# Two-layer graph message passing with residual and layer normalisation

A Trainium2 kernel in raw Bass, and a series of changes to it. Each change is traced through the code, then its result is given.

The first phase walks 196 groups of 512 node rows, four groups per pass. Each of its 49 passes also handles one edge group: it gathers source and destination rows, forms a running segment mean, and stores first-layer rows in `h_tab`. The second phase, `edge_passes`, walks the 49 edge groups again, computes the second and third layers with residual and normalisation, and scatters rows into `out`. TensorE multiplies operands split into high and low parts, ScalarE makes the activations and the high parts except `b1_hi`, VectorE makes the low parts, sums and statistics, and Pool issues the indirect DMAs. Many buffers alternate by parity, and counted semaphores order every handover between engines.

## The inputs

The reference program's inputs, by name, type and shape:

~~~text
x: float32 [100000, 256]
src: int32 [25000]
dst: int32 [25000]
L0_gnn_W1_l: float32 [256, 256]
L0_gnn_b1: float32 [256]
L0_gnn_W1_r: float32 [256, 256]
L0_gnn_W2_l: float32 [256, 256]
L0_gnn_b2: float32 [256]
L0_gnn_W2_r: float32 [256, 256]
L0_gnn_W3: float32 [256, 256]
L0_gnn_b3: float32 [256]
~~~

## The kernel

This version passes the check below. Parts that the changes do not touch are left out, as marked.

~~~python
from contextlib import ExitStack
import concourse.bass as bass
from concourse import mybir
P = 128
S = 4
G = S * P
U = 4
EPS = 1e-5
FAR = 1 << 20
def build(nc, x, src, dst, W1_l, b1, W1_r, W2_l, b2, W2_r, W3, b3, out):
    f32, f32r, i32 = mybir.dt.float32, mybir.dt.float32r, mybir.dt.int32
    ALU, ACT = mybir.AluOpType, mybir.ActivationFunctionType
    N, D = x.shape
    E = src.shape[0]
    K = D // P
    NG = -(-N // G)
    NI = NG // U
    NE = -(-E // G)
    EP = NE * G
    NT = EP // P
    Q = EP // 256
    QF, QR = E // 256, E % 256
    assert NG == NI * U and NE == NI and NT == 2 * Q and N < FAR and QF == Q - 1 and D == 256
    HALF = NE
    MIDDLE = HALF // 2
    PEEL = 5
    X1R, X2R, X3, X1L, X2L = range(5)
    with ExitStack() as ctx:
        def sb(name, shape, dt=f32):
            return ctx.enter_context(nc.sbuf_tensor(name, shape, dt))
        def pb(name):
            return ctx.enter_context(nc.psum_tensor(name, [P, K, G], f32))
        def sem(name):
            return ctx.enter_context(nc.semaphore(name))
        h_tab = nc.dram_tensor("h_tab", [2 * EP, D], f32, kind="Internal").ap()
        xdb_tab = nc.dram_tensor("xdb_tab", [EP, D], f32, kind="Internal").ap()
        slot_tab = nc.dram_tensor("slot_tab", [N, 1], i32, kind="Internal").ap()
        seg_tab = nc.dram_tensor("seg_tab", [NE, 2, G], f32, kind="Internal").ap()
        ident = sb("ident", [P, P])
        w_raw = sb("w_raw", [P, 5, K, D])
        w_hi = sb("w_hi", [P, 5, K, D], f32r)
        w_lo = sb("w_lo", [P, 5, K, D], f32r)
        bias = sb("bias", [P, 2, K])
        b1_row = sb("b1_row", [P, D])
        b3_row = sb("b3_row", [P, D])
        b1_hi = sb("b1_hi", [P, K, 2], f32r)
        b1_lo = sb("b1_lo", [P, K, 2], f32r)
        bias_c = sb("bias_c", [P, K])
        eps = sb("eps", [P, 1])
        xn = sb("xn", [P, U, S, D])
        xb = sb("xb", [P, 2, S, D])
        xt_hi = sb("xt_hi", [P, 2, K, G], f32r)
        xt_lo = sb("xt_lo", [P, 2, K, G], f32r)
        h_full = sb("h_full", [P, 2, K, G])
        h_hi = sb("h_hi", [P, 3, K, G], f32r)
        h_lo = sb("h_lo", [P, 3, K, G], f32r)
        y = sb("y", [P, 2, S, D])
        o = sb("o", [P, 2, S, D])
        stats = sb("stats", [P, S, 6])
        mv = sb("mv", [P, 2, S, 2])
        sd = sb("sd", [P, 2, S])
        rs = sb("rs", [P, 2, S])
        nb = sb("nb", [P, 2, S])
        xe = sb("xe", [P, 2, S, D])
        xe_hi = sb("xe_hi", [P, 2, K, G], f32r)
        xe_lo = sb("xe_lo", [P, 2, K, G], f32r)
        seg = sb("seg", [P, 2, G])
        run = sb("run", [P, K, G])
        mean = sb("mean", [P, K, G])
        mean_hi = sb("mean_hi", [P, K, G], f32r)
        mean_lo = sb("mean_lo", [P, K, G], f32r)
        src_h = sb("src_h", [P, S, D])
        dst_h = sb("dst_h", [P, S, D])
        xdb = sb("xdb", [P, S, D])
        idx = sb("idx", [P, 3, NT], i32)
        own = sb("own", [P, NT], i32)
        base = sb("base", [P, NT], i32)
        slots = sb("slots", [P, NT], i32)
        h_row = sb("h_row", [P, NT], i32)
        e_stage = sb("e_stage", [P, 2, S], i32)
        t_stage = sb("t_stage", [P, 3, S], i32)
        c_stage = sb("c_stage", [P, 2, 2, S], i32)
        pair = [pb(f"pair{n}") for n in range(4)]
        pre = h_full[:, :, :, :].rearrange("p a k g -> p (a k g)")
        e_int = pre[0:Q, 0:1024].bitcast(i32).rearrange("p (a j) -> p a j", a=4)
        fill = pre[:, 1024:1824].bitcast(i32)
        e_f = y[:, :, :, :].rearrange("p a s d -> p (a s) d")[:, 0:4]
        p_src, p_dst, p_prev, p_next = (e_f[0:Q, n] for n in range(4))
        e_w = y[:, :, :, :].rearrange("p a s d -> p (a s) d")
        same, seg_last, count, whole = (e_w[0:Q, n] for n in range(4, 8))
        e_idx = o[:, :, :, :].rearrange("p a s d -> p (a s) d")[:, 0:3]
# ... lines 92 to 127 left out
        def after(eng, s, value):
            if not (isinstance(value, int) and value <= 0):
                eng.wait_ge(s, value)
        def rows(t, g):
            first = min(g * G, N - G) if isinstance(g, int) else g * G
            return t[bass.ds(first, G), :].rearrange("(p s) d -> p s d", s=S)
        def slots_of(t, j, start=0):
            first = j * G + start
            return t[bass.ds(first, G), :].rearrange("(s p) d -> p s d", p=P)
        def passes(eng, body):
            body(0, True, False)
            with eng.Fori(1, NI - 1) as i:
                body(i, False, False)
            body(NI - 1, False, True)
        def edge_passes(eng, step):
            for j in range(PEEL):
                step(j, j % 2, 2)
            with eng.Fori(0, (NE - PEEL - 2) // 4) as m:
                for n in range(4):
                    step(m * 4 + (PEEL + n), (PEEL + n) % 2, 2)
            for j in range(PEEL + (NE - PEEL - 2) // 4 * 4, NE):
                step(j, j % 2, min(NE - 1 - j, 2))
        def slot_use(j, parity, n=16):
            return n * ((j - parity) // 2 + 1) if isinstance(j, int) else (j - parity + 2) * (n // 2)
        def seg_of(b):
            return (seg[:, :, :].rearrange("p a g -> p (a g)"), src_h[:, :, :].rearrange("p s d -> p (s d)"))[b]
        block = ctx.enter_context(nc.Block())
        @block.sync
        def _(sp):
            sp.dma_start(xn[:, 0], rows(x, 0)).then_inc(x_in[0], 16)
            for n, w in enumerate((W1_r, W2_r, W3, W1_l, W2_l)):
                if n == 3:
# ... lines 160 to 176 left out
            def store(g, b):
                sp.wait_ge(o_ok, g + 1)
                sp.dma_start(rows(out, g), o[:, b]).then_inc(y_out[b], 16)
            def edge_store(i, u):
                if u == 0:
                    sp.wait_ge(xdb_ok, i + 1)
                    sp.dma_start(slots_of(xdb_tab, i), xdb[:, :, :]).then_inc(xdb_out, 16)
                if u == 2:
                    sp.wait_ge(src_ok, i + 1)
                    sp.dma_start(slots_of(h_tab, i, EP), src_h[:, :, :]).then_inc(src_out, 16)
                if u == 3:
                    sp.wait_ge(dst_ok, i + 1)
                    sp.dma_start(slots_of(h_tab, i), dst_h[:, :, :]).then_inc(dst_out, 16)
# ... lines 190 to 222 left out
            def load(j, b):
                after(sp, c_hd_ps, (j - 1) * K)
                sp.dma_start(xn[:, 2 + b], slots_of(h_tab, j)).then_inc(c_hd_in[b], 16)
                after(sp, c_mean_ok, j - 1)
                sp.dma_start(seg_of(b), seg_tab[bass.ds(j, 1), :, :].rearrange("j a g -> j (a g)").to_broadcast([P, 2 * G]))\
                    .then_inc(c_seg_in[b], 16)
            def load_x(j, b):
                after(sp, c_y_ok, j - 1)
                sp.dma_start(xb[:, b], slots_of(xdb_tab, j)).then_inc(c_xb_in[b], 16)
# ... lines 232 to 238 left out
            def step(j, b, left):
                if left > 1:
                    load(j + 2, b)
                if left:
                    load_x(j + 1, 1 - b)
            edge_passes(sp, step)
        @block.gpsimd
        def _(pool):
            staged = pool.alloc_register("staged")
            pool.reg_mov(staged, 1)
            def wait_staged():
                pool.wait_ge(stage_ok, pool.snap(staged, min_val=1, max_val=10 * NE))
                pool.reg_add(staged, staged, 1)
# ... lines 252 to 269 left out
            def gather(i, kind, ps, landed):
                after(pool, landed, 16 * S * i)
                after(pool, ps, i * K)
                if kind == 1:
                    after(pool, xdb_ok, i)
                nc.gpsimd.tensor_copy(e_stage[:, kind], idx[:, kind, bass.ds(i * S, S)]).then_inc(stage_ok, 1)
                wait_staged()
                for s in range(S):
                    nc.gpsimd.indirect_dma_start(
                        out=xe[:, kind, s], out_offset=None, in_=x,
                        in_offset=bass.IndirectOffsetOnAxis(ap=e_stage[:, kind, s:s + 1], axis=0)).then_inc(landed, 16)
            def note_slots(n):
                after(pool, tab_out, 16 * S * n)
                nc.gpsimd.tensor_copy(t_stage[:, 0], idx[:, 2, bass.ds(n * S, S)])
                nc.gpsimd.tensor_copy(t_stage[:, 1], own[:, bass.ds(n * S, S)]).then_inc(stage_ok, 1)
                wait_staged()
                for s in range(S):
                    nc.gpsimd.indirect_dma_start(
                        out=slot_tab, out_offset=bass.IndirectOffsetOnAxis(ap=t_stage[:, 0, s:s + 1], axis=0),
                        in_=t_stage[:, 1, s:s + 1], in_offset=None, bounds_check=N - 1, oob_is_err=False).then_inc(tab_out, 16)
            def keep_slots(m):
                pool.wait_ge(slot_in, 16 * S * (m + 1))
                nc.gpsimd.tensor_copy(slots[:, bass.ds(m * S, S)], t_stage[:, 2]).then_inc(slots_ok, 1)
            def look_up(m):
                if isinstance(m, int) and m == 0:
                    pool.wait_ge(tab_out, 16 * S * NE)
                else:
                    keep_slots(m - 1)
                after(pool, slots_ok, m)
                nc.gpsimd.tensor_copy(t_stage[:, 0], idx[:, 0, bass.ds(m * S, S)]).then_inc(stage_ok, 1)
                wait_staged()
                for s in range(S):
                    nc.gpsimd.indirect_dma_start(
                        out=t_stage[:, 2, s:s + 1], out_offset=None, in_=slot_tab,
                        in_offset=bass.IndirectOffsetOnAxis(ap=t_stage[:, 0, s:s + 1], axis=0)).then_inc(slot_in, 16)
            def batch(i, half, phase):
                if phase == 0 or (phase == 1 and half == 0):
                    note_slots(i * 2 + half)
                else:
                    look_up(i * 2 + half - HALF)
            def body(i, first, last, phase):
                for u in range(U):
# ... lines 312 to 315 left out
                    nc.gpsimd.tensor_tensor(xb[:, b], xn[:, u],
                                            b3_row[:, :].unsqueeze(1).to_broadcast([P, S, D]), ALU.add).then_inc(xb_ok, 1)
                    if last and u == 2:
                        keep_slots(NE - 1)
                    if u == 0:
                        pool.wait_ge(xd_in, 16 * S * (i + 1))
                        after(pool, xdb_out, 16 * i)
                        nc.gpsimd.tensor_tensor(xdb[:, :, :], xe[:, 1],
                                                b3_row[:, :].unsqueeze(1).to_broadcast([P, S, D]), ALU.add).then_inc(xdb_ok, 1)
                        batch(i, 0, phase)
                    if u == 1 and not last:
# ... lines 327 to 340 left out
                body(i, False, False, 2)
            body(NI - 1, False, True, 2)
            pool.wait_ge(row_ok, 1)
            pool.wait_ge(src_out, 16 * NE)
            pool.wait_ge(dst_out, 16 * NE)
            pool.wait_ge(xt_ps, NG * K)
            def fetch(j, b):
                after(pool, c_hs_in[b], 0 if isinstance(j, int) and j < 2 else slot_use(j - 2, b, 16 * S))
                after(pool, c_hs_ps, (j - 1) * K)
                nc.gpsimd.tensor_copy(c_stage[:, b, 0], h_row[:, bass.ds(j * S, S)]).then_inc(stage_ok, 1)
                wait_staged()
                for s in range(S):
                    nc.gpsimd.indirect_dma_start(
                        out=xn[:, b, s], out_offset=None, in_=h_tab,
                        in_offset=bass.IndirectOffsetOnAxis(ap=c_stage[:, b, 0, s:s + 1], axis=0)).then_inc(c_hs_in[b], 16)
            def scatter(j, b):
                after(pool, c_out[b], 0 if isinstance(j, int) and j < 2 else slot_use(j - 2, b, 16 * S))
                nc.gpsimd.tensor_copy(c_stage[:, b, 1], idx[:, 2, bass.ds(j * S, S)]).then_inc(stage_ok, 1)
                wait_staged()
                pool.wait_ge(c_o_ok, pool.snap(scattered, min_val=1, max_val=NE))
                pool.reg_add(scattered, scattered, 1)
                for s in range(S):
                    nc.gpsimd.indirect_dma_start(
                        out=out, out_offset=bass.IndirectOffsetOnAxis(ap=c_stage[:, b, 1, s:s + 1], axis=0),
                        in_=o[:, b, s], in_offset=None, bounds_check=N - 1, oob_is_err=False).then_inc(c_out[b], 16)
            scattered = pool.alloc_register("scattered")
            pool.reg_mov(scattered, 1)
            fetch(0, 0)
            fetch(1, 1)
            for b in range(2):
                pool.wait_ge(y_out[b], 16 * (NG // 2))
            def step(j, b, left):
                if left > 1:
                    fetch(j + 2, b)
                if not (isinstance(j, int) and j < 4):
                    scatter(j - 4, b)
                if not left:
                    for n in range(j - 3, j + 1):
                        scatter(n, n % 2)
            edge_passes(pool, step)
            pool.wait_ge(stage_ok, pool.snap(staged) - 1)
            pool.wait_ge(c_o_ok, pool.snap(scattered) - 1)
            pool.wait_ge(c_out[0], 16 * S * (NE // 2 + 1))
            pool.wait_ge(c_out[1], 16 * S * (NE // 2))
        @block.scalar
        def _(act):
            act.wait_ge(cleared, 1)
            FULL = QF * 256
            act.dma_start(e_int[0:QF, 0], src[0:FULL].rearrange("(q j) -> q j", j=256)).then_inc(e_in, 16)
            act.dma_start(e_int[QF:Q, 0, 0:QR], src[FULL:E].rearrange("(a j) -> a j", a=1)).then_inc(e_in, 16)
            act.dma_start(e_int[0:QF, 1], dst[0:FULL].rearrange("(q j) -> q j", j=256)).then_inc(e_in, 16)
# ... lines 392 to 397 left out
            act.wait_ge(w_in, 80)
            nc.scalar.copy(w_hi[:, :, :, :], w_raw[:, :, :, :]).then_inc(w_hi_ok, 1)
            def high_x(g, b, ps):
                act.wait_ge(xt_ps, (g + 1) * K)
                nc.scalar.copy(xt_hi[:, b], ps[:, :, :]).then_inc(xhi_ok, 1)
            def high_h(g, n, h, ps):
                for k in range(K):
                    act.wait_ge(l_ps[n], g * K + k + 1)
                    after(act, hlo_ok[n], g)
                    nc.scalar.activation(h_full[:, n, k], ps[:, k], ACT.Relu, bias=bias[:, n, k:k + 1]).then_inc(hf_ok[n], 1)
                act.wait_ge(hf_ok[n], (g + 1) * K)
                nc.scalar.copy(h_hi[:, h], h_full[:, n]).then_inc(hhi_ok[n], 1)
            def deviation(g, b):
                act.wait_ge(mv_ok, g + 1)
                nc.scalar.activation(sd[:, b], mv[:, b, :, 1], ACT.Sqrt, bias=eps[:, :]).then_inc(sd_ok, 1)
            def normalise(g, b):
                act.wait_ge(nb_ok, g + 1)
                after(act, y_out[b], 8 * (g - b))
                for s in range(S):
                    ins = nc.scalar.activation(o[:, b, s], y[:, b, s], ACT.Identity, bias=nb[:, b, s:s + 1], scale=rs[:, b, s:s + 1])
                ins.then_inc(o_ok, 1)
            def edges(i, u, ps):
                if u == 0:
                    act.wait_ge(xs_ps, (i + 1) * K)
                    nc.scalar.copy(xe_hi[:, 0], ps[:, :, :]).then_inc(xshi_ok, 1)
                if u == 1:
                    act.wait_ge(xd_ps, (i + 1) * K)
                    nc.scalar.copy(xe_hi[:, 1], ps[:, :, :]).then_inc(xdhi_ok, 1)
                if u == 2:
                    act.wait_ge(mean_ok, i + 1)
                    nc.scalar.copy(mean_hi[:, :, :], mean[:, :, :]).then_inc(mhi_ok, 1)
            high_x(0, 0, pair[2])
            act.wait_ge(b_in, 96)
# ... lines 431 to 435 left out
            def body(i, first, last):
                for u in range(U):
                    g = i * U + u
                    if not (last and u >= 2):
                        high_x(g + 2, u % 2, pair[u])
                    if not (first and u < 2):
                        deviation(g - 2, u % 2)
                    if not (last and u == 3):
                        high_h(g + 1, 0, (u + 1) % 2, pair[(u + 1) % 4])
                    edges(i, u, pair[(u + 2) % 4])
                    if not (first and u < 2):
                        normalise(g - 2, u % 2)
                    high_h(g, 1, 2, pair[u])
                if last:
                    for n in (NG - 2, NG - 1):
                        deviation(n, n % 2)
                        normalise(n, n % 2)
            passes(act, body)
            def dst_high(j, b):
                act.wait_ge(c_hd_ps, (j + 1) * K)
                nc.scalar.copy(xe_hi[:, b], pair[1][:, :, :]).then_inc(c_hdhi_ok, 1)
            def mean_high(j, b):
                act.wait_ge(c_mean_ok, j + 1)
                nc.scalar.copy(xt_hi[:, b], mean[:, :, :]).then_inc(c_mhi_ok, 1)
            def second(j, k):
                after(act, c_hlo_ok, j)
                act.wait_ge(c_l2_ps, j * K + k + 1)
                nc.scalar.activation(h_full[:, 1, k], pair[2][:, k], ACT.Relu, bias=bias_c[:, k:k + 1]).then_inc(c_hf_ok, 1)
            def second_high(j, b):
                act.wait_ge(c_hf_ok, (j + 1) * K)
                nc.scalar.copy(h_hi[:, b], h_full[:, 1]).then_inc(c_hhi_ok, 1)
            def deviation_edges(j, b):
                act.wait_ge(c_mv_ok, j + 1)
                nc.scalar.activation(sd[:, b], mv[:, b, :, 1], ACT.Sqrt, bias=eps[:, :]).then_inc(c_sd_ok, 1)
            def finish_edges(j, b):
                after(act, c_out[b], 0 if isinstance(j, int) and j < 2 else slot_use(j - 2, b, 16 * S))
                act.wait_ge(c_nb_ok, j + 1)
                for s in range(S):
                    ins = nc.scalar.activation(o[:, b, s], y[:, b, s], ACT.Identity, bias=nb[:, b, s:s + 1], scale=rs[:, b, s:s + 1])
                ins.then_inc(c_o_ok, 1)
            act.wait_ge(dst_out, 16 * NE)
            act.wait_ge(hlo_ok[1], NG)
            dst_high(0, 0)
            mean_high(0, 0)
            act.wait_ge(bias_ok, 1)
            def step(j, b, left):
                if left:
                    dst_high(j + 1, 1 - b)
                if isinstance(j, int) and j == 0:
                    for n in range(2):
                        act.wait_ge(y_out[n], 16 * (NG // 2))
                if not (isinstance(j, int) and j < 3):
                    finish_edges(j - 3, 1 - b)
                second(j, 0)
                if left:
                    mean_high(j + 1, 1 - b)
                second(j, 1)
                second_high(j, b)
                if not (isinstance(j, int) and j < 2):
                    deviation_edges(j - 2, b)
                if not left:
                    finish_edges(j - 2, b)
                    for n, c in ((j - 1, 1 - b), (j, b)):
                        deviation_edges(n, c)
                        finish_edges(n, c)
            edge_passes(act, step)
        @block.vector
        def _(dve):
            done = [0]
            def link(ins):
                done[0] += 1
                ins.then_inc(prep, 1)
                dve.wait_ge(prep, done[0])
            dve.wait_ge(cleared, 5)
# ... lines 510 to 525 left out
            for n in range(3):
                for h in range(2):
                    c = (2 * n + h) * P
                    nc.vector.tensor_copy(idx[:, n, h:NT:2], pair[1][:, c // G, c % G:c % G + Q]).then_inc(idx_ok, 1)
            dve.wait_ge(turned_pre, 2)
            link(nc.vector.tensor_copy(rows3[0:1, 0:2], pair[3][0:1, 0, 0:256].rearrange("p (n c) -> p n c", n=2)))
            link(nc.vector.tensor_tensor_scan(rows3[0:1, 2, 0:Q], rows3[0:1, 1, 0:Q], rows3[0:1, 0, 0:Q], 0.0, ALU.mult, ALU.add))
            link(nc.vector.tensor_copy(tr[0:1, 2, 1:Q], rows3[0:1, 2, 0:Q - 1]))
            assert done[0] == PREP_CARRY
            dve.wait_ge(w_hi_ok, 1)
            nc.vector.tensor_tensor(w_lo[:, X1R], w_raw[:, X1R], w_hi[:, X1R].bitcast(f32), ALU.subtract).then_inc(w_ok, 1)
            def low_x(g, b, ps):
                dve.wait_ge(xhi_ok, g + 1)
                nc.vector.tensor_tensor(xt_lo[:, b], ps[:, :, :], xt_hi[:, b].bitcast(f32), ALU.subtract).then_inc(xlo_ok, 1)
            def low_h(g, n, h):
                dve.wait_ge(hhi_ok[n], g + 1)
                nc.vector.tensor_tensor(h_lo[:, h], h_full[:, n], h_hi[:, h].bitcast(f32), ALU.subtract).then_inc(hlo_ok[n], 1)
            low_x(0, 0, pair[2])
            nc.vector.tensor_tensor(w_lo[:, X1R + 1:], w_raw[:, X1R + 1:], w_hi[:, X1R + 1:].bitcast(f32), ALU.subtract).then_inc(w_ok, 1)
            dve.wait_ge(turned_pre, 3)
            link(nc.vector.tensor_copy(rows3[:, 1, 0:1], pair[3][:, 0, 0:1]))
            link(nc.vector.scalar_tensor_tensor(count, whole, rows3[0:Q, 1, 0:1], count, ALU.mult, ALU.add))
            link(nc.vector.reciprocal(rdeg[0:Q, :], count))
            assert done[0] == PREP_RDEG
            dve.wait_ge(cleared, 7)
            low_h(0, 0, 0)
            dve.wait_ge(b_in, 96)
            nc.vector.tensor_scalar(b1_row[:, :], b1_row[:, :], -1.0, None, ALU.mult).then_inc(b1_ok, 1)
            nc.vector.tensor_copy(b1_hi[:, :, :], bias[:, 0].unsqueeze(2).to_broadcast([P, K, 2])).then_inc(b1_ok, 1)
            dve.wait_ge(b1_ok, 2)
            nc.vector.tensor_tensor(b1_lo[:, :, :], bias[:, 0].unsqueeze(2).to_broadcast([P, K, 2]), b1_hi[:, :, :].bitcast(f32),
                                    ALU.subtract).then_inc(b1_ok, 1)
            low_x(1, 1, pair[3])
            def residual(g, b, l3, y_s, ps):
                dve.wait_ge(l3, (g + 1) * K)
                nc.vector.tensor_tensor(y[:, b].rearrange("p s d -> p (s d)"), ps[:, :, :].rearrange("p k g -> p (k g)"),
                                        xb[:, b].rearrange("p s d -> p (s d)"), ALU.add).then_inc(y_s, 1)
            def moments(g, b, y_s, stats_s, mv_s):
                sums(g, b, y_s, stats_s)
                averages(g, b, stats_s, mv_s)
            def sums(g, b, y_s, stats_s):
                dve.wait_ge(y_s, g + 1)
                for s in range(S):
                    ins = nc.vector.bn_stats(stats[:, s], y[:, b, s])
                ins.then_inc(stats_s, 1)
            def averages(g, b, stats_s, mv_s):
                dve.wait_ge(w_hi_ok, 1)
                dve.wait_ge(stats_s, g + 1)
                aggregate(b, mv_s)
            def aggregate(b, mv_s):
                for s in range(S):
                    ins = nc.vector.bn_aggr(mv[:, b, s], stats[:, s])
                ins.then_inc(mv_s, 1)
            def factors(g, b, sd_s, rs_s, nb_s):
                dve.wait_ge(sd_s, g + 1)
                nc.vector.reciprocal(rs[:, b], sd[:, b]).then_inc(rs_s, 1)
                dve.wait_ge(rs_s, g + 1)
                nc.vector.scalar_tensor_tensor(nb[:, b], mv[:, b, :, 0], -1.0, rs[:, b], ALU.mult, ALU.mult).then_inc(nb_s, 1)
            def residual_rows(g, b, ps):
                dve.wait_ge(xb_ok, g + 1)
                after(dve, o_ok, g - 1)
                residual(g, b, l3_ps, y_ok, ps)
            def moments_rows(g, b):
                moments(g, b, y_ok, stats_ok, mv_ok)
            def factors_rows(g, b):
                factors(g, b, sd_ok, rs_ok, nb_ok)
            def edges(i, u, ps):
                if u == 0:
                    dve.wait_ge(xshi_ok, i + 1)
                    nc.vector.tensor_tensor(xe_lo[:, 0], ps[:, :, :], xe_hi[:, 0].bitcast(f32), ALU.subtract).then_inc(xs_ok, 1)
                    dve.wait_ge(seg_in, 16 * (i + 1))
                    for k in range(K):
                        after(dve, run_ok, (i - 1) * K + k + 1)
                        nc.vector.tensor_tensor_scan(run[:, k], seg[:, 0], ps[:, k], run[:, k, G - 1:G], ALU.mult, ALU.add)\
                            .then_inc(run_ok, 1)
                if u == 1:
                    dve.wait_ge(xdhi_ok, i + 1)
                    nc.vector.tensor_tensor(xe_lo[:, 1], ps[:, :, :], xe_hi[:, 1].bitcast(f32), ALU.subtract).then_inc(xd_ok, 1)
                    dve.wait_ge(run_ok, (i + 1) * K)
                    nc.vector.tensor_tensor(mean[:, :, :], run[:, :, :], seg[:, 1:2].to_broadcast([P, K, G]), ALU.mult).then_inc(mean_ok, 1)
                if u == 2:
                    after(dve, src_out, 16 * i)
                    dve.wait_ge(src_ps, (i + 1) * K)
                    nc.vector.tensor_tensor(src_h[:, :, :], ps[:, :, :].rearrange("p k (s d) -> p (k s) d", s=2),
                                            b1_row[:, :].unsqueeze(1).to_broadcast([P, S, D]), ALU.max).then_inc(src_ok, 1)
                    dve.wait_ge(mhi_ok, i + 1)
                    nc.vector.tensor_tensor(mean_lo[:, :, :], mean[:, :, :], mean_hi[:, :, :].bitcast(f32), ALU.subtract).then_inc(mlo_ok, 1)
                if u == 3:
                    after(dve, dst_out, 16 * i)
                    dve.wait_ge(dst_ps, (i + 1) * K)
                    nc.vector.tensor_tensor(dst_h[:, :, :], ps[:, :, :].rearrange("p k (s d) -> p (k s) d", s=2),
                                            b1_row[:, :].unsqueeze(1).to_broadcast([P, S, D]), ALU.max).then_inc(dst_ok, 1)
            def body(i, first, last):
                for u in range(U):
# ... lines 620 to 623 left out
                        factors_rows(g - 2, u % 2)
                    if not (last and u == 3):
                        low_h(g + 1, 0, (u + 1) % 2)
                    edges(i, u, pair[(u + 2) % 4])
                    if first and u == 1:
                        dve.wait_ge(seg_out, 64)
                    if not (first and u == 0):
                        residual_rows(g - 1, (u + 1) % 2, pair[(u + 3) % 4])
                        moments_rows(g - 1, (u + 1) % 2)
                    low_h(g, 1, 2)
                    if last and u == 2:
                        dve.wait_ge(slots_ok, NE)
                        nc.vector.tensor_tensor(h_row[:, :], slots[:, :], base[:, :], ALU.min).then_inc(row_ok, 1)
                if last:
                    factors_rows(NG - 2, 0)
                    residual_rows(NG - 1, 1, pair[3])
                    moments_rows(NG - 1, 1)
                    factors_rows(NG - 1, 1)
            passes(dve, body)
            nc.vector.memset(run[:, :, G - 1:G], 0.0).then_inc(c_run_ok, K)
            def scan(j, b):
                dve.wait_ge(c_seg_in[b], slot_use(j, b))
                for k in range(K):
                    dve.wait_ge(c_hs_ps, j * K + k + 1)
                    dve.wait_ge(c_run_ok, j * K + k + 1)
                    nc.vector.tensor_tensor_scan(run[:, k], seg_of(b)[:, 0:G], pair[0][:, k], run[:, k, G - 1:G], ALU.mult, ALU.add)\
                        .then_inc(c_run_ok, 1)
            def means(j, b):
                dve.wait_ge(c_run_ok, (j + 2) * K)
                after(dve, c_mhi_ok, j)
                nc.vector.tensor_tensor(mean[:, :, :], run[:, :, :], seg_of(b)[:, G:2 * G].unsqueeze(1).to_broadcast([P, K, G]), ALU.mult)\
                    .then_inc(c_mean_ok, 1)
            def low_dst(j, b):
                dve.wait_ge(c_hdhi_ok, j + 1)
                nc.vector.tensor_tensor(xe_lo[:, b], pair[1][:, :, :], xe_hi[:, b].bitcast(f32), ALU.subtract).then_inc(c_hdlo_ok, 1)
            def mean_low(j, b):
                dve.wait_ge(c_mhi_ok, j + 1)
                nc.vector.tensor_tensor(xt_lo[:, b], mean[:, :, :], xt_hi[:, b].bitcast(f32), ALU.subtract).then_inc(c_mlo_ok, 1)
            def low_second(j, b):
                dve.wait_ge(c_hhi_ok, j + 1)
                nc.vector.tensor_tensor(h_lo[:, b], h_full[:, 1], h_hi[:, b].bitcast(f32), ALU.subtract).then_inc(c_hlo_ok, 1)
            def residual_edges(j, b):
                dve.wait_ge(c_xb_in[b], slot_use(j, b))
                after(dve, c_o_ok, j - 1)
                residual(j, b, c_l3_ps, c_y_ok, pair[3])
            def averages_edges(j, b):
                averages(j, b, c_stats_ok, c_mv_ok)
            def factors_edges(j, b):
                factors(j, b, c_sd_ok, c_rs_ok, c_nb_ok)
            scan(0, 0)
# ... lines 674 to 679 left out
            dve.wait_ge(o_ok, NG)
            def step(j, b, left):
                early = isinstance(j, int) and j < 2
                if not early:
                    residual_edges(j - 2, b)
                if not (isinstance(j, int) and j < 3):
                    factors_edges(j - 3, 1 - b)
                if left:
                    scan(j + 1, 1 - b)
                    low_dst(j + 1, 1 - b)
                    means(j + 1, 1 - b)
                if not early:
                    sums(j - 2, b, c_y_ok, c_stats_ok)
                if left:
                    mean_low(j + 1, 1 - b)
                if not early:
                    averages_edges(j - 2, b)
                low_second(j, b)
                if not left:
                    factors_edges(j - 2, b)
                    for n, c in ((j - 1, 1 - b), (j, b)):
                        residual_edges(n, c)
                        sums(n, c, c_y_ok, c_stats_ok)
                        averages_edges(n, c)
                        factors_edges(n, c)
            edge_passes(dve, step)
        @block.tensor
        def _(pe):
            def turn(ps, rows_of, k):
                for s in range(S):
                    ins = nc.tensor.transpose(ps[:, k, s * P:(s + 1) * P], rows_of[:, s, k * P:(k + 1) * P], ident[:, :])
                return ins
            def columns(parts, ps, m):
                first = True
                for w, hi, lo in parts:
                    for k in range(K):
                        for wx, a in ((w_hi, hi), (w_lo, hi), (w_hi, lo)):
                            end = k == K - 1 and a is lo and w == parts[-1][0]
                            ins = nc.tensor.matmul(ps[:, m], wx[:, w, k, m * P:(m + 1) * P], a[:, k], start=first, stop=end)
                            first = False
                return ins
            def by_rows(parts, ps, s):
                first = True
                for w, hi, lo in parts:
                    for k in range(K):
                        for a, wx in ((hi, w_hi), (hi, w_lo), (lo, w_hi)):
                            end = k == K - 1 and a is lo and w == parts[-1][0]
                            ins = nc.tensor.matmul(ps[:, s // 2, s % 2 * D:(s % 2 + 1) * D], a[:, k, s * P:(s + 1) * P],
                                                   wx[:, w, k], start=first, stop=end)
                            first = False
                return ins
            def turn_rows(i, u, ps):
                pe.wait_ge(x_in[u], 16 * (i + 1))
                for k in range(K):
                    turn(ps, xn[:, u], k).then_inc(xt_ps, 1)
            def first_layer(b, ps):
                for m in range(K):
                    columns([(X1R, xt_hi[:, b], xt_lo[:, b])], ps, m).then_inc(l_ps[0], 1)
            def second_layer(h, ps):
                for m in range(K):
                    columns([(X2R, h_hi[:, h], h_lo[:, h])], ps, m).then_inc(l_ps[1], 1)
            def third_layer(g, ps):
                pe.wait_ge(hlo_ok[1], g + 1)
                for s in range(S):
                    ins = by_rows([(X3, h_hi[:, 2], h_lo[:, 2])], ps, s)
                    if s % 2:
                        ins.then_inc(l3_ps, 1)
            pe.wait_ge(cleared, 3)
            turn_rows(0, 0, pair[2])
            pe.wait_ge(cleared, 5)
            pe.wait_ge(prep, PREP_IDX)
            for c in range(6):
                ins = nc.tensor.transpose(pair[1][:, c // S, c % S * P:(c % S + 1) * P], e_idx[:, c // 2, c % 2 * P:(c % 2 + 1) * P], ident[:, :])
            ins.then_inc(turned_pre, 1)
            pe.wait_ge(prep, PREP_ENDS)
            for n in range(2):
                ins = nc.tensor.transpose(pair[3][:, 0, n * P:(n + 1) * P], tr[:, n], ident[:, :])
            ins.then_inc(turned_pre, 1)
            pe.wait_ge(prep, PREP_CARRY)
            nc.tensor.transpose(pair[3][:, 0, 0:P], tr[:, 2], ident[:, :]).then_inc(turned_pre, 1)
            pe.wait_ge(w_ok, 1)
            pe.wait_ge(xlo_ok, 1)
# ... lines 762 to 766 left out
            def edges(i, u, ps):
                xs, xd = (xe_hi[:, 0], xe_lo[:, 0]), (xe_hi[:, 1], xe_lo[:, 1])
                if u == 0:
                    pe.wait_ge(xs_in, 16 * S * (i + 1))
                    for k in range(K):
                        turn(ps, xe[:, 0], k).then_inc(xs_ps, 1)
                if u == 1:
                    pe.wait_ge(xd_in, 16 * S * (i + 1))
                    for k in range(K):
                        turn(ps, xe[:, 1], k).then_inc(xd_ps, 1)
                if u == 2:
                    pe.wait_ge(xs_ok, i + 1)
                    for s in range(S):
                        ins = by_rows([(X1R, *xs)], ps, s)
                        if s % 2:
                            ins.then_inc(src_ps, 1)
                if u == 3:
                    pe.wait_ge(mlo_ok, i + 1)
                    pe.wait_ge(xd_ok, i + 1)
                    for s in range(S):
                        ins = by_rows([(X1R, *xd), (X1L, mean_hi, mean_lo)], ps, s)
                        if s % 2:
                            ins.then_inc(dst_ps, 1)
            def edges_left(i, u):
                if u == 0:
                    after(pe, dst_ok, i)
                if u == 1:
                    pe.wait_ge(xs_ok, i + 1)
                    pe.wait_ge(run_ok, (i + 1) * K)
                if u == 2:
                    pe.wait_ge(xd_ok, i + 1)
                if u == 3:
                    pe.wait_ge(src_ok, i + 1)
            def body(i, first, last):
                for u in range(U):
# ... lines 802 to 811 left out
                    if not (first and u == 0):
                        third_layer(g - 1, pair[(u + 3) % 4])
                    pe.wait_ge(hlo_ok[0], g + 1)
                    if not (last and u >= 2):
                        pe.wait_ge(xlo_ok, g + 3)
                    second_layer(u % 2, pair[u])
                if last:
                    third_layer(NG - 1, pair[3])
            passes(pe, body)
            def last_layer(g, b, low_ok, y_s, l3):
                pe.wait_ge(low_ok, g + 1)
                after(pe, y_s, g)
                for s in range(S):
                    ins = by_rows([(X3, h_hi[:, b], h_lo[:, b])], pair[3], s)
                    if s % 2:
                        ins.then_inc(l3, 1)
            pe.wait_ge(src_ok, NE)
            pe.wait_ge(dst_ok, NE)
            pe.wait_ge(y_ok, NG - 1)
            pe.wait_ge(b1_ok, 3)
            for m in range(K):
                first = True
                for w in (X2R, X2L):
                    for k in range(K):
                        for wx, a in ((w_hi, b1_hi), (w_lo, b1_hi), (w_hi, b1_lo)):
                            ins = nc.tensor.matmul(pair[2][:, 0, 2 * m:2 * m + 2], wx[:, w, k, m * P:(m + 1) * P], a[:, k],
                                                   start=first, stop=w == X2L and k == K - 1 and a is b1_lo)
                            first = False
            ins.then_inc(bias_ps, 1)
            def turn_edges(j, b):
                pe.wait_ge(c_hs_in[b], slot_use(j, b, 16 * S))
                pe.wait_ge(c_run_ok, (j + 1) * K)
                for k in range(K):
                    turn(pair[0], xn[:, b], k).then_inc(c_hs_ps, 1)
                pe.wait_ge(c_hd_in[b], slot_use(j, b))
                after(pe, c_hdlo_ok, j)
                for k in range(K):
                    turn(pair[1], xn[:, 2 + b], k).then_inc(c_hd_ps, 1)
            turn_edges(0, 0)
            pe.wait_ge(bias_ok, 1)
            def step(j, b, left):
                if left:
                    turn_edges(j + 1, 1 - b)
                if isinstance(j, int) and j == 0:
                    pe.wait_ge(y_ok, NG)
                pe.wait_ge(c_mlo_ok, j + 1)
                pe.wait_ge(c_hdlo_ok, j + 1)
                after(pe, c_hf_ok, j * K)
                for m in range(K):
                    columns([(X2R, xe_hi[:, b], xe_lo[:, b]), (X2L, xt_hi[:, b], xt_lo[:, b])], pair[2], m).then_inc(c_l2_ps, 1)
                if not (isinstance(j, int) and j == 0):
                    last_layer(j - 1, 1 - b, c_hlo_ok, c_y_ok, c_l3_ps)
                if not left:
                    last_layer(j, b, c_hlo_ok, c_y_ok, c_l3_ps)
            edge_passes(pe, step)
PREP_IDX = 8
PREP_ENDS = 12
PREP_CARRY = 15
PREP_RDEG = 18
_INS = ["x", "src", "dst", "L0_gnn_W1_l", "L0_gnn_b1", "L0_gnn_W1_r", "L0_gnn_W2_l", "L0_gnn_b2",
        "L0_gnn_W2_r", "L0_gnn_W3", "L0_gnn_b3"]
_OUTS = [((100000, 256), "float32")]
def kernel(**inputs):
# ... lines 875 to 880 left out
    for name in _INS:
        a = _np.ascontiguousarray(inputs[name])
        arrays[f"in_{name}_dram"] = a
        args.append(nc.dram_tensor(f"in_{name}_dram", a.shape, _mybir.dt.from_np(a.dtype), kind="ExternalInput").ap())
    for i, (shape, dtype) in enumerate(_OUTS):
        dt = _mybir.dt.from_np(_np.dtype(dtype))
        args.append(nc.dram_tensor(f"out_{i}_dram", shape, dt, kind="ExternalOutput").ap())
# ... lines 888 to 892 left out
~~~

## The check

Each version is built for the chip and then run in the instruction-level simulator with its race detector on. The run must end, and the outputs must be finite and agree with the reference within bounds. A version can fail by a data race (a PSUM bank conflict among them), a semaphore race, a deadlock, NaN or inf, wrong values, a read of memory that it has not written, or a refusal by the build. The simulator fills memory that was never written with NaN and refuses most reads of bytes that still belong to an earlier tile.

## Change 1, to the kernel above

~~~diff
--- before.py
+++ after.py
@@ -36,17 +36,10 @@
         xdb_tab = nc.dram_tensor("xdb_tab", [EP, D], f32, kind="Internal").ap()
         slot_tab = nc.dram_tensor("slot_tab", [N, 1], i32, kind="Internal").ap()
         seg_tab = nc.dram_tensor("seg_tab", [NE, 2, G], f32, kind="Internal").ap()
-        ident = sb("ident", [P, P])
+        pad = sb("pad", [P, 480])
         w_raw = sb("w_raw", [P, 5, K, D])
         w_hi = sb("w_hi", [P, 5, K, D], f32r)
         w_lo = sb("w_lo", [P, 5, K, D], f32r)
-        bias = sb("bias", [P, 2, K])
-        b1_row = sb("b1_row", [P, D])
-        b3_row = sb("b3_row", [P, D])
-        b1_hi = sb("b1_hi", [P, K, 2], f32r)
-        b1_lo = sb("b1_lo", [P, K, 2], f32r)
-        bias_c = sb("bias_c", [P, K])
-        eps = sb("eps", [P, 1])
         xn = sb("xn", [P, U, S, D])
         xb = sb("xb", [P, 2, S, D])
         xt_hi = sb("xt_hi", [P, 2, K, G], f32r)
@@ -56,11 +49,6 @@
         h_lo = sb("h_lo", [P, 3, K, G], f32r)
         y = sb("y", [P, 2, S, D])
         o = sb("o", [P, 2, S, D])
-        stats = sb("stats", [P, S, 6])
-        mv = sb("mv", [P, 2, S, 2])
-        sd = sb("sd", [P, 2, S])
-        rs = sb("rs", [P, 2, S])
-        nb = sb("nb", [P, 2, S])
         xe = sb("xe", [P, 2, S, D])
         xe_hi = sb("xe_hi", [P, 2, K, G], f32r)
         xe_lo = sb("xe_lo", [P, 2, K, G], f32r)
@@ -72,6 +60,19 @@
         src_h = sb("src_h", [P, S, D])
         dst_h = sb("dst_h", [P, S, D])
         xdb = sb("xdb", [P, S, D])
+        ident = sb("ident", [P, P])
+        bias = sb("bias", [P, 2, K])
+        b1_row = sb("b1_row", [P, D])
+        b3_row = sb("b3_row", [P, D])
+        b1_hi = sb("b1_hi", [P, K, 2], f32r)
+        b1_lo = sb("b1_lo", [P, K, 2], f32r)
+        bias_c = sb("bias_c", [P, K])
+        eps = sb("eps", [P, 1])
+        stats = sb("stats", [P, S, 6])
+        mv = sb("mv", [P, 2, S, 2])
+        sd = sb("sd", [P, 2, S])
+        rs = sb("rs", [P, 2, S])
+        nb = sb("nb", [P, 2, S])
         idx = sb("idx", [P, 3, NT], i32)
         own = sb("own", [P, NT], i32)
         base = sb("base", [P, NT], i32)
@@ -347,24 +348,17 @@
             def fetch(j, b):
                 after(pool, c_hs_in[b], 0 if isinstance(j, int) and j < 2 else slot_use(j - 2, b, 16 * S))
                 after(pool, c_hs_ps, (j - 1) * K)
-                nc.gpsimd.tensor_copy(c_stage[:, b, 0], h_row[:, bass.ds(j * S, S)]).then_inc(stage_ok, 1)
-                wait_staged()
                 for s in range(S):
                     nc.gpsimd.indirect_dma_start(
                         out=xn[:, b, s], out_offset=None, in_=h_tab,
-                        in_offset=bass.IndirectOffsetOnAxis(ap=c_stage[:, b, 0, s:s + 1], axis=0)).then_inc(c_hs_in[b], 16)
+                        in_offset=bass.IndirectOffsetOnAxis(ap=h_row[:, j * S + s:j * S + s + 1], axis=0)).then_inc(c_hs_in[b], 16)
             def scatter(j, b):
                 after(pool, c_out[b], 0 if isinstance(j, int) and j < 2 else slot_use(j - 2, b, 16 * S))
-                nc.gpsimd.tensor_copy(c_stage[:, b, 1], idx[:, 2, bass.ds(j * S, S)]).then_inc(stage_ok, 1)
-                wait_staged()
-                pool.wait_ge(c_o_ok, pool.snap(scattered, min_val=1, max_val=NE))
-                pool.reg_add(scattered, scattered, 1)
+                pool.wait_ge(c_o_ok, j + 1)
                 for s in range(S):
                     nc.gpsimd.indirect_dma_start(
-                        out=out, out_offset=bass.IndirectOffsetOnAxis(ap=c_stage[:, b, 1, s:s + 1], axis=0),
+                        out=out, out_offset=bass.IndirectOffsetOnAxis(ap=idx[:, 2, j * S + s:j * S + s + 1], axis=0),
                         in_=o[:, b, s], in_offset=None, bounds_check=N - 1, oob_is_err=False).then_inc(c_out[b], 16)
-            scattered = pool.alloc_register("scattered")
-            pool.reg_mov(scattered, 1)
             fetch(0, 0)
             fetch(1, 1)
             for b in range(2):
@@ -377,9 +371,9 @@
                 if not left:
                     for n in range(j - 3, j + 1):
                         scatter(n, n % 2)
-            edge_passes(pool, step)
+            for j in range(NE):
+                step(j, j % 2, min(NE - 1 - j, 2))
             pool.wait_ge(stage_ok, pool.snap(staged) - 1)
-            pool.wait_ge(c_o_ok, pool.snap(scattered) - 1)
             pool.wait_ge(c_out[0], 16 * S * (NE // 2 + 1))
             pool.wait_ge(c_out[1], 16 * S * (NE // 2))
         @block.scalar
~~~

The change reorders the SBUF buffers around a new `pad`, lets `fetch` and `scatter` take offsets directly from `h_row` and `idx`, drops `scattered`, and unrolls Pool's edge loop. Two things are to be checked: whether `h_row` and `idx[:, 2]` are complete and unchanged whenever an indirect DMA reads them, and whether waiting for `c_o_ok` at `j + 1` guarantees that `o[:, b]` holds group `j`.

`h_row` has one printed writer, the `ALU.min` instruction that increments `row_ok`, and Pool passes `pool.wait_ge(row_ok, 1)` before `fetch(0, 0)`. The only printed writes to `idx` are the six preamble copies. `note_slots` already reads `idx[:, 2]` on Pool for all 49 groups, and `look_up(0)` waits for their `tab_out`. Those lines are unchanged and race-free in the kernel above, so the order that serves them lies ahead of `scatter` on the same queue. No printed line rewrites either table, and the unrolled `j` makes each column `j * S + s` a constant. The staging increments leave together with their waits.

`finish_edges` puts `c_o_ok` on the last of four activations, and the Trainium skill's PSUM page calls ScalarE's queue strict FIFO. Steps 3 to 48 finish groups 0 to 45 and the last step adds 46, 47 and 48, so a count of `j + 1` means groups 0 to `j` have been written to `o`. `finish_edges(j + 2)` waits for `c_out[b]` at 64·((j − b)/2 + 1), so slot `b` keeps group `j` until its four scatters land.

Verdict: it passes the check.

Result: the version passed the check.

## Change 2, to the kernel above

~~~diff
--- before.py
+++ after.py
@@ -377,9 +377,9 @@
                 if not left:
                     for n in range(j - 3, j + 1):
                         scatter(n, n % 2)
-            edge_passes(pool, step)
+            for j in range(NE):
+                step(j, j % 2, min(NE - 1 - j, 2))
             pool.wait_ge(stage_ok, pool.snap(staged) - 1)
-            pool.wait_ge(c_o_ok, pool.snap(scattered) - 1)
             pool.wait_ge(c_out[0], 16 * S * (NE // 2 + 1))
             pool.wait_ge(c_out[1], 16 * S * (NE // 2))
         @block.scalar
~~~

The change unrolls Pool's edge loop in Python over all `NE` groups and removes Pool's closing wait on `c_o_ok`, keeping the staging copies and both registers. Two things are to be checked: whether the snapped values of `staged` and `scattered` name the right count at every unrolled wait, and whether the waits in `scatter` and on `c_out` cover everything the removed wait ordered.

With 25000 edges `NE` is 49. `edge_passes` runs steps 0 to 4, then ten trips of four for 5 to 44, then 45 to 48; the Python loop runs the same 49 steps. `min(NE - 1 - j, 2)` gives 2 up to step 46, then 1 and 0, which matches. `fetch` is called 2 + 47 = 49 times and `scatter` 45 + 4 = 49 times, for groups 0 to 48 in order. Each call of `wait_staged` snaps `staged` anew and then adds 1, after exactly one `stage_ok` increment. `scattered` starts at 1, so `scatter(j, b)` waits for `c_o_ok` at `j + 1`, and the last value that it snaps, 49, stays within `max_val=NE`.

The removed wait asked for `snap(scattered) - 1`, which is 49. `scatter(48, 0)` has already waited for 49 on the same queue. The closing waits ask `c_out[0]` for 64·25 and `c_out[1]` for 64·24, which are all the scatters of 25 even and 24 odd groups. Every output write has landed when Pool ends.

Verdict: it passes the check.

Result: the version passed the check.

## Change 3, on top of change 1

~~~diff
--- before.py
+++ after.py
@@ -45,21 +45,24 @@
         xt_hi = sb("xt_hi", [P, 2, K, G], f32r)
         xt_lo = sb("xt_lo", [P, 2, K, G], f32r)
         h_full = sb("h_full", [P, 2, K, G])
-        h_hi = sb("h_hi", [P, 3, K, G], f32r)
-        h_lo = sb("h_lo", [P, 3, K, G], f32r)
+        h1_hi = sb("h1_hi", [P, 2, K, G], f32r)
+        h1_lo = sb("h1_lo", [P, 2, K, G], f32r)
         y = sb("y", [P, 2, S, D])
         o = sb("o", [P, 2, S, D])
         xe = sb("xe", [P, 2, S, D])
-        xe_hi = sb("xe_hi", [P, 2, K, G], f32r)
-        xe_lo = sb("xe_lo", [P, 2, K, G], f32r)
         seg = sb("seg", [P, 2, G])
         run = sb("run", [P, K, G])
         mean = sb("mean", [P, K, G])
-        mean_hi = sb("mean_hi", [P, K, G], f32r)
-        mean_lo = sb("mean_lo", [P, K, G], f32r)
         src_h = sb("src_h", [P, S, D])
         dst_h = sb("dst_h", [P, S, D])
         xdb = sb("xdb", [P, S, D])
+        shift = sb("shift", [P, 16])
+        h2_hi = sb("h2_hi", [P, 2, K, G], f32r)
+        h2_lo = sb("h2_lo", [P, 2, K, G], f32r)
+        xe_hi = sb("xe_hi", [P, 2, K, G], f32r)
+        xe_lo = sb("xe_lo", [P, 2, K, G], f32r)
+        mean_hi = sb("mean_hi", [P, K, G], f32r)
+        mean_lo = sb("mean_lo", [P, K, G], f32r)
         ident = sb("ident", [P, P])
         bias = sb("bias", [P, 2, K])
         b1_row = sb("b1_row", [P, D])
@@ -80,7 +83,7 @@
         h_row = sb("h_row", [P, NT], i32)
         e_stage = sb("e_stage", [P, 2, S], i32)
         t_stage = sb("t_stage", [P, 3, S], i32)
-        c_stage = sb("c_stage", [P, 2, 2, S], i32)
+        h_hi, h_lo = (h1_hi, h2_hi), (h1_lo, h2_lo)
         pair = [pb(f"pair{n}") for n in range(4)]
         pre = h_full[:, :, :, :].rearrange("p a k g -> p (a k g)")
         e_int = pre[0:Q, 0:1024].bitcast(i32).rearrange("p (a j) -> p a j", a=4)
@@ -400,7 +403,7 @@
                     after(act, hlo_ok[n], g)
                     nc.scalar.activation(h_full[:, n, k], ps[:, k], ACT.Relu, bias=bias[:, n, k:k + 1]).then_inc(hf_ok[n], 1)
                 act.wait_ge(hf_ok[n], (g + 1) * K)
-                nc.scalar.copy(h_hi[:, h], h_full[:, n]).then_inc(hhi_ok[n], 1)
+                nc.scalar.copy(h_hi[n][:, h], h_full[:, n]).then_inc(hhi_ok[n], 1)
             def deviation(g, b):
                 act.wait_ge(mv_ok, g + 1)
                 nc.scalar.activation(sd[:, b], mv[:, b, :, 1], ACT.Sqrt, bias=eps[:, :]).then_inc(sd_ok, 1)
@@ -439,7 +442,7 @@
                     edges(i, u, pair[(u + 2) % 4])
                     if not (first and u < 2):
                         normalise(g - 2, u % 2)
-                    high_h(g, 1, 2, pair[u])
+                    high_h(g, 1, 0, pair[u])
                 if last:
                     for n in (NG - 2, NG - 1):
                         deviation(n, n % 2)
@@ -457,7 +460,7 @@
                 nc.scalar.activation(h_full[:, 1, k], pair[2][:, k], ACT.Relu, bias=bias_c[:, k:k + 1]).then_inc(c_hf_ok, 1)
             def second_high(j, b):
                 act.wait_ge(c_hf_ok, (j + 1) * K)
-                nc.scalar.copy(h_hi[:, b], h_full[:, 1]).then_inc(c_hhi_ok, 1)
+                nc.scalar.copy(h2_hi[:, b], h_full[:, 1]).then_inc(c_hhi_ok, 1)
             def deviation_edges(j, b):
                 act.wait_ge(c_mv_ok, j + 1)
                 nc.scalar.activation(sd[:, b], mv[:, b, :, 1], ACT.Sqrt, bias=eps[:, :]).then_inc(c_sd_ok, 1)
@@ -533,7 +536,7 @@
                 nc.vector.tensor_tensor(xt_lo[:, b], ps[:, :, :], xt_hi[:, b].bitcast(f32), ALU.subtract).then_inc(xlo_ok, 1)
             def low_h(g, n, h):
                 dve.wait_ge(hhi_ok[n], g + 1)
-                nc.vector.tensor_tensor(h_lo[:, h], h_full[:, n], h_hi[:, h].bitcast(f32), ALU.subtract).then_inc(hlo_ok[n], 1)
+                nc.vector.tensor_tensor(h_lo[n][:, h], h_full[:, n], h_hi[n][:, h].bitcast(f32), ALU.subtract).then_inc(hlo_ok[n], 1)
             low_x(0, 0, pair[2])
             nc.vector.tensor_tensor(w_lo[:, X1R + 1:], w_raw[:, X1R + 1:], w_hi[:, X1R + 1:].bitcast(f32), ALU.subtract).then_inc(w_ok, 1)
             dve.wait_ge(turned_pre, 3)
@@ -624,7 +627,7 @@
                     if not (first and u == 0):
                         residual_rows(g - 1, (u + 1) % 2, pair[(u + 3) % 4])
                         moments_rows(g - 1, (u + 1) % 2)
-                    low_h(g, 1, 2)
+                    low_h(g, 1, 0)
                     if last and u == 2:
                         dve.wait_ge(slots_ok, NE)
                         nc.vector.tensor_tensor(h_row[:, :], slots[:, :], base[:, :], ALU.min).then_inc(row_ok, 1)
@@ -655,7 +658,7 @@
                 nc.vector.tensor_tensor(xt_lo[:, b], mean[:, :, :], xt_hi[:, b].bitcast(f32), ALU.subtract).then_inc(c_mlo_ok, 1)
             def low_second(j, b):
                 dve.wait_ge(c_hhi_ok, j + 1)
-                nc.vector.tensor_tensor(h_lo[:, b], h_full[:, 1], h_hi[:, b].bitcast(f32), ALU.subtract).then_inc(c_hlo_ok, 1)
+                nc.vector.tensor_tensor(h2_lo[:, b], h_full[:, 1], h2_hi[:, b].bitcast(f32), ALU.subtract).then_inc(c_hlo_ok, 1)
             def residual_edges(j, b):
                 dve.wait_ge(c_xb_in[b], slot_use(j, b))
                 after(dve, c_o_ok, j - 1)
@@ -731,11 +734,11 @@
                     columns([(X1R, xt_hi[:, b], xt_lo[:, b])], ps, m).then_inc(l_ps[0], 1)
             def second_layer(h, ps):
                 for m in range(K):
-                    columns([(X2R, h_hi[:, h], h_lo[:, h])], ps, m).then_inc(l_ps[1], 1)
+                    columns([(X2R, h1_hi[:, h], h1_lo[:, h])], ps, m).then_inc(l_ps[1], 1)
             def third_layer(g, ps):
                 pe.wait_ge(hlo_ok[1], g + 1)
                 for s in range(S):
-                    ins = by_rows([(X3, h_hi[:, 2], h_lo[:, 2])], ps, s)
+                    ins = by_rows([(X3, h2_hi[:, 0], h2_lo[:, 0])], ps, s)
                     if s % 2:
                         ins.then_inc(l3_ps, 1)
             pe.wait_ge(cleared, 3)
@@ -816,7 +819,7 @@
                 pe.wait_ge(low_ok, g + 1)
                 after(pe, y_s, g)
                 for s in range(S):
-                    ins = by_rows([(X3, h_hi[:, b], h_lo[:, b])], pair[3], s)
+                    ins = by_rows([(X3, h2_hi[:, b], h2_lo[:, b])], pair[3], s)
                     if s % 2:
                         ins.then_inc(l3, 1)
             pe.wait_ge(src_ok, NE)
~~~

The change splits `h_hi` and `h_lo` into two-slot pairs for each layer, moves several buffers, adds `shift`, and removes `c_stage`. Two things are to be checked: whether `third_layer` has finished reading slot 0 of `h2_hi` and `h2_lo` before `second_high` and `low_second` first write it, and whether every writer and reader of the old slots names the same new buffer and slot.

`third_layer(NG - 1, pair[3])` is the last first-phase reader of slot 0 of `h2_hi` and `h2_lo`. Its matmuls bring `l3_ps` to `NG * K`; `residual_rows(NG - 1, 1, pair[3])` waits for that and raises `y_ok` to `NG`. PE's step 0 waits `y_ok` at `NG` before its first `columns`. Those give `c_l2_ps`, which `second(0, k)` awaits; that gives `c_hf_ok`, which `second_high(0, 0)` awaits; `low_second(0, 0)` then waits for `c_hhi_ok`. So both writes follow the read.

`high_h` and `low_h` index the tuples by `n`. Layer 0 goes to `h1_*` at slot `(u + 1) % 2`, and `second_layer` reads `h1_*` at `u % 2`. Layer 1 goes to `h2_*[:, 0]`, where `third_layer` reads. `second_high`, `low_second` and `last_layer` all use `h2_*[:, b]`. Within the first phase, `high_h(g, 1, 0, pair[u])` awaits `second_layer` of `g`, issued after `third_layer(g - 1)`; the Trainium skill's TensorE page says matmuls complete in program order. `fetch` and `scatter` in the version it starts from read `h_row` and `idx`, so no printed line needs `c_stage`.

Verdict: it passes the check.

Result: the version passed the check.
